# A change to a kernel

A Trainium2 kernel in Tile for eight cores. Each change is traced through the code before it is run; then its result is given, and at the end why.

## The reference

~~~python
import numpy as np
import jax
import jax.numpy as jnp
def _softmax(x, axis=-1):
    return jax.nn.softmax(x, axis=axis)
def _gelu(x):
    return jax.nn.gelu(x, approximate=True)
def _silu(x):
    return jax.nn.silu(x)
def _sigmoid(x):
    return jax.nn.sigmoid(x)
def _layernorm(x, axis=-1, eps=1e-05):
    m = jnp.mean(x, axis=axis, keepdims=True)
    v = jnp.var(x, axis=axis, keepdims=True)
    return (x - m) / jnp.sqrt(v + eps)
def _scatter_add(tgt, idx, src, axis=0):
    return tgt.at[idx].add(src)
def _segment_sum(src, seg, n):
    return jax.ops.segment_sum(src, seg, n)
kernel_name = 'mk_cond_resid_d2_seqx_r8_57bb48'
def setup_float32(seed: int=0):
    np.random.seed(seed)
    _w = jnp.asarray
    def _rec_inputs():
        import jax
        import jax.numpy as jnp
        _rk = jax.random.key(0)
        x = -0.0002071 + 1 * jax.random.normal(jax.random.fold_in(_rk, 1), (128, 32, 128), jnp.float32)
        _lenS = 32 - jax.random.randint(jax.random.fold_in(_rk, 7), (128,), 0, max(1, 32 // 4) + 1, jnp.int32)
        _lenS2 = 32 - jax.random.randint(jax.random.fold_in(_rk, 8), (128,), 0, max(1, 32 // 4) + 1, jnp.int32)
        cond_8 = jax.random.uniform(jax.random.fold_in(_rk, 11), (128, 8), jnp.float32, 0.0, 0.983423)
        return (x, cond_8)
    x, cond_8 = _rec_inputs()
    def _L0_cond_setup():
        import jax, jax.numpy as jnp
        import numpy as np
        R = 16
        ALPHA = 32.0
        SCALING = ALPHA / R
        key = jax.random.key(0)
        ks = jax.random.split(key, 6)
        B, T, C, O, E = (16, 1500, 128, 128, 8)
        x = jax.random.normal(ks[0], (B, T, C), dtype=jnp.float32)
        w = jax.random.uniform(ks[1], (B, E), dtype=jnp.float32)
        W_base = jax.random.normal(ks[2], (O, C), dtype=jnp.float32) * 0.02
        b_base = jax.random.normal(ks[3], (O,), dtype=jnp.float32) * 0.02
        As = jax.random.normal(ks[4], (E, R, C), dtype=jnp.float32) * 0.02
        Bs = jax.random.normal(ks[5], (E, O, R), dtype=jnp.float32) * 0.02
        return {'x': x, 'w': w, 'W_base': W_base, 'b_base': b_base, 'As': As, 'Bs': Bs}
    _L0_cond_all = _L0_cond_setup()
    _L0_cond_in = {k: v for k, v in _L0_cond_all.items() if k in ('W_base', 'b_base', 'As', 'Bs')}
    del _L0_cond_all
    def _L1_cond_setup():
        import jax, jax.numpy as jnp
        import numpy as np
        TOP_K = 2
        NUM_MOE_LAYERS = 12
        def _gemma_mlp(x, gate_w, up_w, down_w):
            g = jnp.einsum('bsh,hi->bsi', x, gate_w)
            u = jnp.einsum('bsh,hi->bsi', x, up_w)
            return jnp.einsum('bsi,ih->bsh', jax.nn.gelu(g, approximate=True) * u, down_w)
        key = jax.random.key(0)
        ks = jax.random.split(key, 8)
        B, S, H, I, E = (32, 32, 128, 512, 8)
        std = 0.02
        return {'x': jax.random.normal(ks[0], (B, S, H), jnp.float32), 'router_logits': jax.random.normal(ks[1], (B, E), jnp.float32), 'skill_gate': jax.random.normal(ks[2], (E, H, I), jnp.float32) * std, 'skill_up': jax.random.normal(ks[3], (E, H, I), jnp.float32) * std, 'skill_down': jax.random.normal(ks[4], (E, I, H), jnp.float32) * std, 'shared_gate': jax.random.normal(ks[5], (H, I), jnp.float32) * std, 'shared_up': jax.random.normal(ks[6], (H, I), jnp.float32) * std, 'shared_down': jax.random.normal(ks[7], (I, H), jnp.float32) * std}
    _L1_cond_all = _L1_cond_setup()
    _L1_cond_in = {k: v for k, v in _L1_cond_all.items() if k in ('skill_gate', 'skill_up', 'skill_down', 'shared_gate', 'shared_up', 'shared_down')}
    del _L1_cond_all
    return {'x': x, 'cond_8': cond_8, 'L0_cond_W_base': _L0_cond_in['W_base'], 'L0_cond_b_base': _L0_cond_in['b_base'], 'L0_cond_As': _L0_cond_in['As'], 'L0_cond_Bs': _L0_cond_in['Bs'], 'L1_cond_skill_gate': _L1_cond_in['skill_gate'], 'L1_cond_skill_up': _L1_cond_in['skill_up'], 'L1_cond_skill_down': _L1_cond_in['skill_down'], 'L1_cond_shared_gate': _L1_cond_in['shared_gate'], 'L1_cond_shared_up': _L1_cond_in['shared_up'], 'L1_cond_shared_down': _L1_cond_in['shared_down']}
def reference_float32(x, cond_8, L0_cond_W_base, L0_cond_b_base, L0_cond_As, L0_cond_Bs, L1_cond_skill_gate, L1_cond_skill_up, L1_cond_skill_down, L1_cond_shared_gate, L1_cond_shared_up, L1_cond_shared_down):
    import jax
    import jax.numpy as jnp
    def _L0_cond_ref(x, w, W_base, b_base, As, Bs):
        import jax, jax.numpy as jnp
        import numpy as np
        R = 16
        ALPHA = 32.0
        SCALING = ALPHA / R
        out = jnp.einsum('btc,oc->bto', x, W_base) + b_base
        h = jnp.einsum('btc,erc->bter', x, As)
        lora = jnp.einsum('bter,eor,be->bto', h, Bs, w)
        return out + lora * SCALING
    def _L1_cond_ref(x, router_logits, skill_gate, skill_up, skill_down, shared_gate, shared_up, shared_down):
        import jax, jax.numpy as jnp
        import numpy as np
        TOP_K = 2
        NUM_MOE_LAYERS = 12
        def _gemma_mlp(x, gate_w, up_w, down_w):
            g = jnp.einsum('bsh,hi->bsi', x, gate_w)
            u = jnp.einsum('bsh,hi->bsi', x, up_w)
            return jnp.einsum('bsi,ih->bsh', jax.nn.gelu(g, approximate=True) * u, down_w)
        B = x.shape[0]
        E = skill_gate.shape[0]
        rw = jax.nn.softmax(router_logits.astype(jnp.float32), axis=-1)
        w, sel = jax.lax.top_k(rw, TOP_K)
        w = w / w.sum(axis=-1, keepdims=True)
        w = w.astype(x.dtype)
        scale = 1.0 / NUM_MOE_LAYERS
        w = scale * w + (1.0 - scale) * jax.lax.stop_gradient(w)
        dense_w = jnp.zeros((B, E), x.dtype).at[jnp.arange(B)[:, None], sel].add(w)
        def step(acc, params):
            g, u, d, we = params
            return (acc + we[:, None, None] * _gemma_mlp(x, g, u, d), None)
        out, _ = jax.lax.scan(step, jnp.zeros_like(x), (skill_gate, skill_up, skill_down, dense_w.T))
        out = out + _gemma_mlp(x, shared_gate, shared_up, shared_down)
        return out
    x = x + _L0_cond_ref(x, cond_8, L0_cond_W_base, L0_cond_b_base, L0_cond_As, L0_cond_Bs)
    x = x + _L1_cond_ref(x, cond_8, L1_cond_skill_gate, L1_cond_skill_up, L1_cond_skill_down, L1_cond_shared_gate, L1_cond_shared_up, L1_cond_shared_down)
    return x
_drawn_inputs = setup_float32
def setup_float32(seed=0):
    import zlib
    import numpy as np
    out = dict(_drawn_inputs(seed))
    spreads = {}
    factors = {'L0_cond_b_base': 2.833,
     'L1_cond_skill_gate': 6.463,
     'L1_cond_skill_up': 6.396,
     'L1_cond_skill_down': 6.392,
     'L1_cond_shared_gate': 4.607,
     'L1_cond_shared_up': 4.525,
     'L1_cond_shared_down': 4.523}
    for name, (base, spread) in spreads.items():
        noise = np.random.default_rng([zlib.crc32(name.encode()), seed]).standard_normal(out[name].shape)
        drawn = base * np.exp(spread * noise) if base else spread * noise
        out[name] = jnp.asarray(drawn.astype(out[name].dtype))
    for name, factor in factors.items():
        out[name] = (out[name] * factor).astype(out[name].dtype)
    return out
def setup_inputs():
    return {k: jnp.asarray(v).astype(jnp.bfloat16) for k, v in setup_float32(0).items()}
def reference(**inputs):
    out = reference_float32(**{k: v.astype(jnp.float32) for k, v in inputs.items()})
    return jax.tree.map(lambda v: v.astype(jnp.bfloat16), out)
~~~

## The kernel

This version passes the check below.

~~~python
from contextlib import ExitStack
import ml_dtypes
import numpy as np
import concourse.bass as bass
import concourse.tile as tile
from concourse import mybir
from concourse.dve_ops import TENSOR_TENSOR_REDUCE
from concourse.libnrt import PhysicalAddress
from concourse.masks import make_identity
from concourse.replica_groups import get_dma_mask_from_physical, logical_to_physical_core_id
BF = mybir.dt.bfloat16
F32 = mybir.dt.float32
I32 = mybir.dt.int32
U32 = mybir.dt.uint32
U16 = mybir.dt.uint16
ACT = mybir.ActivationFunctionType
ALU = mybir.AluOpType
AX = mybir.AxisListType
ET = mybir.EngineType
R8 = ("core_b", "core_a", "hbm")
SLOT = [0, 1, 4, 5, 2, 3, 6, 7]
def input_shard_spec():
    return {"x": (R8, None, None), "cond_8": (R8, None)}
def _table():
    t = np.zeros((16, 321), np.float32)
    t[:, 177:193] = np.eye(16)
    for s in range(16):
        t[s, 0:128] = 16.0 * ((np.arange(128) % 16) == s)
        t[s, 128:144] = s < np.arange(16)
        t[s, 128 + s] = -100.0
        t[s, 144] = s
        t[s, 193:321] = (np.arange(128) // 8) == s
    t[:, 145:153] = np.arange(8)
    t[:, 153:161] = 16 * np.arange(8) + 100
    t[:, 161:177] = np.arange(16) - 100
    return t.astype(ml_dtypes.bfloat16)
def kernel(tc: tile.TileContext, ins: dict, outs: list) -> None:
    nc = tc.nc
    out = outs[0]
    x, cond = ins["x"], ins["cond_8"]
    table = nc.inline_tensor(_table(), name="route_table")
    with (
        tc.sbuf_pool(name="const", bufs=1) as cp,
        tc.sbuf_pool(name="wts", bufs=1) as wp,
        tc.sbuf_pool(name="act", bufs=1) as ap,
        tc.sbuf_pool(name="work", bufs=5) as kp,
        tc.psum_pool(name="pg", bufs=3) as pg,
        tc.psum_pool(name="pu", bufs=3) as pu,
        tc.psum_pool(name="py", bufs=2) as py,
        tc.manual_schedule(),
        ExitStack() as es,
    ):
        xtok = ap.tile([128, 4, 128], BF, name="xtok")
        nc.sync.dma_start(out=xtok[:].rearrange("p j f -> p (j f)"),
                          in_=x[:, :, :].rearrange("s t f -> (s t f)").rearrange("(p f) -> p f", p=128))
        as_ = cp.tile([128, 128], BF, name="as_")
        nc.sync.dma_start(out=as_[:], in_=ins["L0_cond_As"][:, :, :].rearrange("e r c -> (e r) c"))
        cond16 = cp.tile([16, 8], BF, name="cond16")
        nc.scalar.dma_start(out=cond16[:], in_=cond[:, :])
        bs = cp.tile([128, 8, 16], BF, name="bs")
        nc.scalar.dma_start(out=bs[:], in_=ins["L0_cond_Bs"][:, :, :].rearrange("e o r -> o e r"))
        nc.scalar.preload_act_table(ACT.Gelu_apprx_tanh)
        ct = cp.tile([16, 321], BF, name="ct")
        nc.gpsimd.dma_start(out=ct[:], in_=table[:, :])
        wb = cp.tile([128, 128], BF, name="wb")
        nc.gpsimd.dma_start(out=wb[:], in_=ins["L0_cond_W_base"][:, :])
        bb = cp.tile([128, 1], BF, name="bb")
        nc.gpsimd.dma_start(out=bb[:], in_=ins["L0_cond_b_base"][:].rearrange("(p o) -> p o", o=1))
        ident = cp.tile([128, 128], BF, name="ident")
        make_identity(nc, ident[:])
        sg = wp.tile([128, 512], BF, name="sg")
        su = wp.tile([128, 512], BF, name="su")
        sd = wp.tile([128, 4, 128], BF, name="sd")
        WG = [wp.tile([128, 2, 512], BF, name=f"wg{j}") for j in range(4)]
        WU = [wp.tile([128, 2, 512], BF, name=f"wu{j}") for j in range(4)]
        WD = [wp.tile([128, 2, 4, 128], BF, name=f"wd{j}") for j in range(4)]
        def ldg(t, n, j):
            nc.sync.dma_start(out=t[j][:], in_=ins[n][2 * j:2 * j + 2].rearrange("e h i -> h e i"))
        def ldd(j):
            (nc.gpsimd if j == 3 else nc.sync).dma_start(out=WD[j][:].rearrange("p e c h -> p e (c h)"),
                              in_=ins["L1_cond_skill_down"][2 * j:2 * j + 2].rearrange("e (p c) h -> p e (c h)", c=4))
        nc.sync.dma_start(out=sg[:], in_=ins["L1_cond_shared_gate"][:, :])
        ldg(WG, "L1_cond_skill_gate", 0)
        nc.sync.dma_start(out=su[:], in_=ins["L1_cond_shared_up"][:, :])
        ldg(WU, "L1_cond_skill_up", 0)
        ldd(0)
        for j in range(1, 4):
            ldg(WG, "L1_cond_skill_gate", j)
            ldg(WU, "L1_cond_skill_up", j)
            if j < 3:
                ldd(j)
        zz = cp.tile([128, 512], BF, name="zz")
        nc.vector.memset(zz[:], 0.0)
        oneb = cp.tile([16, 128], BF, name="oneb")
        nc.vector.memset(oneb[:], 1.0)
        ci = [cp.tile([128, 2], U16, name=f"ci{b}") for b in range(4)]
        for t in ci[2:]:
            nc.vector.memset(t[:], 0)
        xbuf = ap.tile([128, 1024 + 512 + 1024], BF, name="xbuf")
        nc.gpsimd.memset(xbuf[:, 0:1024].bitcast(F32), 0.0)
        nc.gpsimd.memset(xbuf[:, 1536:2560].bitcast(F32), 0.0)
        nc.gpsimd.dma_start(out=sd[:], in_=ins["L1_cond_shared_down"][:, :].rearrange("(p c) h -> p c h", c=4))
        x1T = xbuf[:, 1024:1536]
        ypad0 = ap.tile([128, 1056], BF, name="ypad0")
        yr = [ap.tile([128, m * 32], BF, name=f"y{b}") for b, m in enumerate((65, 34, 17, 17))]
        ypad1 = ap.tile([128, 1056], BF, name="ypad1")
        nc.vector.memset(ypad0[:].bitcast(F32), 0.0)
        nc.vector.memset(yr[0][:].bitcast(F32), 0.0)
        PIECES = [(1, 1, 0), (4, 2, 0), (2, 2, 0), (6, 2, 0), (1, 1, 1), (4, 2, 1), (2, 2, 1), (6, 2, 1)]
        got = [ap.tile([128, m, 256], BF, name=f"got{s0}{h}") for s0, m, h in PIECES]
        wm = pu.tile([128, 512], F32, name="wm", tag="u")
        def warm(n, w=512):
            for i in range(n):
                nc.tensor.matmul(wm[:, 0:w], lhsT=zz[:, 0:128], rhs=zz[:, 0:w], start=True, stop=True)
        warm(5)
        regs = {}
        for en, vs in ((nc.tensor, (1,)), (nc.scalar, (1,)), (nc.vector, (1,))):
            regs[en.engine] = {v: en.to_reg(v) for v in vs}
        cf = cp.tile([16, 8], F32, name="cf")
        nc.vector.tensor_copy(cf[:], cond16[:])
        crep = cp.tile([16, 8, 16], BF, name="crep")
        nc.vector.tensor_copy(crep[:], cond16[:].unsqueeze(2).to_broadcast([16, 8, 16]))
        m8 = cp.tile([16, 8], F32, name="m8")
        nc.vector.max(out=m8[:], in_=cf[:])
        ix = cp.tile([16, 8], U32, name="ix")
        nc.vector.max_index(out=ix[:], in_max=m8[:], in_values=cf[:])
        tps = [pg.tile([128, 2, 128], BF, name=f"tp{i}", tag="g") for i in range(2)]
        tqa = pg.tile([128, 128], BF, name="tqa", tag="g")
        pr = py.tile([128, 512], F32, name="pr", tag="y")
        main = [py.tile([128, 2, 128], F32, name="main0", tag="y")]
        l0w = [cp.tile([128, 128], BF, name=f"l0w{i}") for i in range(3)]
        xTt = [ap.tile([128, 2, 128], BF, name=f"xT{i}") for i in range(2)]
        xTh = [t[:].rearrange("p j t -> p (j t)") for t in xTt]
        for j in range(2):
            nc.tensor.transpose(tps[0][:, j, :], xtok[:, j, :], ident[:])
        nc.tensor.transpose(tqa[:], as_[:], ident[:])
        for j in range(2):
            nc.tensor.transpose(tps[1][:, j, :], xtok[:, 2 + j, :], ident[:])
        nc.tensor.matmul(pr[:, 16:32], lhsT=crep[:].rearrange("s e r -> s (e r)"), rhs=ident[0:16, 0:16], start=True, stop=True)
        def l0_x(j):
            nc.tensor.matmul(main[0][:, j, :], lhsT=xtok[:, j, :], rhs=ident[:], start=(j == 0), stop=False, skip_group_check=True)
        l0_x(0)
        nc.vector.tensor_copy(xTt[0][:], tps[0][:])
        nc.scalar.copy(l0w[0][:], tqa[:])
        nc.scalar.copy(xTt[1][:], tps[1][:])
        w2 = cp.tile([128, 16], F32, name="w2")
        nc.vector.tensor_scalar_mul(w2[:], pr[:, 16:32], 2.0)
        ixr = cp.tile([16, 2], F32, name="ixr")
        nc.vector.tensor_copy(ixr[:], ix[:, 0:2])
        ixf = cp.tile([16, 2], F32, name="ixf")
        nc.vector.tensor_tensor(out=ixf[:, 0:1], in0=ixr[:, 0:1], in1=ixr[:, 1:2], op=ALU.min)
        nc.vector.tensor_tensor(out=ixf[:, 1:2], in0=ixr[:, 0:1], in1=ixr[:, 1:2], op=ALU.max)
        tqw = pu.tile([128, 128], BF, name="tqw", tag="u")
        ph = [pu.tile([128, 512], F32, name=f"ph{i}", tag="u") for i in range(2)]
        tqb = pg.tile([128, 128], BF, name="tqb", tag="g")
        main.append(pg.tile([128, 2, 128], F32, name="main1", tag="g"))
        for i in range(2):
            nc.tensor.matmul(ph[i][:, 0:256], lhsT=l0w[0][:], rhs=xTh[i], start=True, stop=True)
            if i == 0:
                nc.tensor.transpose(tqw[:], wb[:], ident[:])
                nc.scalar.copy(l0w[1][:], tqw[:])
        l0_x(1)
        nc.tensor.transpose(tqb[:], bs[:].rearrange("o e r -> o (e r)"), ident[:])
        nc.scalar.copy(l0w[2][:], tqb[:])
        hts = [ap.tile([128, 2, 16, 8], BF, name=f"hts{i}") for i in range(2)]
        def lora(i):
            nc.vector.tensor_tensor(out=hts[i][:], in0=ph[i][:, 0:256].rearrange("p (j s t) -> p j s t", j=2, t=8),
                                    in1=w2[:].unsqueeze(1).unsqueeze(3).to_broadcast([128, 2, 16, 8]), op=ALU.mult)
        lora(0)
        lt = cp.tile([16, 2], F32, name="lt")
        mk = cp.tile([16, 2, 8], BF, name="mk")
        nc.vector.tensor_tensor(out=mk[:], in0=ct[:, 145:153].unsqueeze(1).to_broadcast([16, 2, 8]),
                                in1=ixf[:].unsqueeze(2).to_broadcast([16, 2, 8]), op=ALU.is_equal)
        lora(1)
        nc.vector.tensor_tensor(out=lt[:, 0:1], in0=ixr[:, 0:1], in1=ixr[:, 1:2], op=ALU.is_lt)
        mm = cp.tile([16, 8], BF, name="mm")
        nc.gpsimd.tensor_add(mm[:], mk[:, 0, :], mk[:, 1, :])
        d01 = cp.tile([16, 2], F32, name="d01")
        nc.gpsimd.tensor_sub(d01[:, 0:1], m8[:, 0:1], m8[:, 1:2])
        nc.gpsimd.tensor_sub(d01[:, 1:2], m8[:, 1:2], m8[:, 0:1])
        nc.gpsimd.tensor_scalar(out=lt[:, 1:2], in0=lt[:, 0:1], scalar1=2.0, scalar2=-1.0, op0=ALU.mult, op1=ALU.add)
        dd = cp.tile([16, 2], F32, name="dd")
        nc.gpsimd.tensor_scalar(out=dd[:], in0=d01[:], scalar1=lt[:, 1:2], scalar2=None, op0=ALU.mult)
        for i in range(2):
            nc.tensor.matmul(main[i][:].rearrange("p j t -> p (j t)"), lhsT=l0w[1][:], rhs=xTh[i], start=(i == 1), stop=False, skip_group_check=True)
        bbf = cp.tile([128, 1], F32, name="bbf")
        nc.scalar.copy(bbf[:], bb[:])
        x1h = x1T.rearrange("p (t h j) -> p h j t", h=2, j=2)
        def l0_end(i):
            nc.tensor.matmul(main[i][:].rearrange("p j t -> p (j t)"), lhsT=l0w[2][:], rhs=hts[i][:].rearrange("p j s t -> p (j s t)"),
                             start=False, stop=True, skip_group_check=True)
        l0_end(0)
        nc.scalar.activation(out=x1h[:, 0], in_=main[0][:], func=ACT.Identity, bias=bbf[:], scale=1.0)
        th = cp.tile([16, 2], F32, name="th")
        nc.scalar.activation(out=th[:], in_=dd[:], func=ACT.Tanh, scale=0.5)
        wk = cp.tile([16, 3], BF, name="wk")
        nc.gpsimd.tensor_scalar(out=wk[:, 0:2], in0=th[:], scalar1=0.5, scalar2=0.5, op0=ALU.mult, op1=ALU.add)
        w6 = cp.tile([16, 2], F32, name="w6")
        nc.gpsimd.tensor_tensor(out=w6[:], in0=wk[:, 0:2], in1=mk[:, :, 6], op=ALU.mult)
        nc.gpsimd.tensor_add(wk[:, 2:3], w6[:, 0:1], w6[:, 1:2])
        l0_end(1)
        nc.vector.scalar_tensor_tensor(out=x1h[:, 1], in0=main[1][:], scalar=bbf[:], in1=xTt[1][:], op0=ALU.add, op1=ALU.add)
        nc.tensor.matmul(pr[0:16, 0:8], lhsT=ct[:, 128:144], rhs=mm[:], start=True, stop=True)
        nc.tensor.matmul(pr[:, 8:16], lhsT=oneb[:], rhs=mm[:], start=True, stop=True)
        oo = cp.tile([16, 8, 16], BF, name="oo")
        nc.vector.tensor_tensor(out=oo[:], in0=pr[0:16, 0:8].unsqueeze(2).to_broadcast([16, 8, 16]),
                                in1=ct[:, 161:177].unsqueeze(1).to_broadcast([16, 8, 16]), op=ALU.is_equal)
        cnt = cp.tile([1, 8], I32, name="cnt")
        nc.vector.tensor_scalar(out=cnt[:], in0=pr[0:1, 8:16], scalar1=1.0, scalar2=32.0, op0=ALU.max, op1=ALU.mult)
        sr = cp.tile([16, 8], F32, name="sr")
        nc.vector.tensor_add(sr[:], pr[0:16, 0:8], ct[:, 153:161])
        pd = cp.tile([16, 2, 8], F32, name="pd")
        nc.gpsimd.tensor_tensor(out=pd[:], in0=mk[:], in1=sr[:].unsqueeze(1).to_broadcast([16, 2, 8]), op=ALU.mult)
        s6 = cp.tile([16, 1], BF, name="s6")
        nc.gpsimd.tensor_tensor(out=s6[:], in0=mm[:, 6:7], in1=sr[:, 6:7], op=ALU.mult)
        pi = py.tile([128, 256], F32, name="pi", tag="y")
        xl = cp.tile([16, 8], BF, name="xl")
        xi = cp.tile([128, 8], U16, name="xi")
        sl = cp.tile([128, 3], I32, name="sl")
        wt = cp.tile([128, 3], F32, name="wt")
        xs = [ap.tile([128, 2, 16, 32], BF, name=f"xs{j}") for j in range(4)]
        def xgather(j):
            nc.gpsimd.indirect_copy(xs[j][:].rearrange("p e s t -> p (e s t)").bitcast(F32).rearrange("p (n t) -> p n t", t=16),
                                    x1T.bitcast(F32).rearrange("p (s t) -> p s t", t=16), xi[:, 2 * j:2 * j + 2], i_know_this_is_slow=True)
        def lists_x():
            nc.tensor.matmul(pi[:, 0:8], lhsT=ct[:, 0:128], rhs=xl[:], start=True, stop=True)
            nc.tensor.matmul(pi[:, 64:66], lhsT=ct[:, 0:128], rhs=sid[:], start=True, stop=True)
            nc.tensor.matmul(pi[:, 66:67], lhsT=ct[:, 0:128], rhs=s6[:], start=True, stop=True)
            nc.tensor.matmul(pi[:, 32:35], lhsT=ct[:, 193:321], rhs=wk[:], start=True, stop=True)
            nc.vector.tensor_copy(xi[:], pi[:, 0:8])
            nc.vector.tensor_copy(sl[:], pi[:, 64:67])
            for j in range(4):
                xgather(j)
        def lists_clamp():
            nc.gpsimd.tensor_scalar(out=ci[0][:], in0=sl[:, 0:2], scalar1=1024, scalar2=None, op0=ALU.min)
            cm = cp.tile([128, 2], I32, name="cm")
            nc.gpsimd.tensor_scalar(out=cm[:], in0=sl[:, 0:2], scalar1=-1008, scalar2=0, op0=ALU.add, op1=ALU.max)
            nc.gpsimd.tensor_scalar(out=ci[1][:], in0=cm[:], scalar1=528, scalar2=None, op0=ALU.min)
            for b, o in ((2, -1520), (3, -1776)):
                nc.gpsimd.tensor_scalar(out=ci[b][:, 0:1], in0=sl[:, 4 - b:5 - b], scalar1=o, scalar2=0, op0=ALU.add, op1=ALU.max)
        def loads(eng_type):
            _, vals = nc.values_load_multi_w_load_instructions(
                cnt[0:1, 0:8], engines=[eng_type], min_val=1, max_val=512,
                skip_runtime_bounds_check_because="counts are clamped to 1..16 where they are computed")
            return vals
        shp = {}
        def shapes(en):
            one = (regs[en.engine][1],) * 2
            vals = loads(en.engine)
            shp[en.engine] = []
            for e in range(0, 8, 4):
                sr_ = [en.shape_register(e + i) for i in range(4)]
                en.move_shape(sr_, [[(one[0], vals[e + i]), one, one, one] for i in range(4)])
                shp[en.engine].extend(sr_)
        hs = ap.tile([128, 4, 512], BF, name="hs")
        x1v = x1T.rearrange("p (t h j) -> p h j t", h=2, j=2)
        hsv = hs[:].rearrange("p c (t h j) -> p c h j t", h=2, j=2)
        base = {}
        def base_mm(c):
            if c < 0:
                base[0] = py.tile([128, 2, 2, 128], F32, name="base", tag="y")
            for h in range(2):
                for j in range(2):
                    nc.tensor.matmul(base[0][:, h, j, :], lhsT=x1v[:, h, j] if c < 0 else hsv[:, c, h, j], rhs=ident[:] if c < 0 else sd[:, c, :],
                                     start=(c < 0 and h == 0 and j == 0), stop=(c == 3), skip_group_check=True)
        units = [("s", c) for c in range(4)] + [(e, c) for e in range(8) for c in range(4)]
        n = len(units)
        G, U, GE, HH, Y = {}, {}, {}, {}, {}
        def dyn(t, e, en):
            return t.shape_from_register(shp[en.engine][e])
        x1H, hs0 = (t.rearrange("p (t h j) -> p h t j", h=2, j=2) for t in (x1T, hs[:, 0, :]))
        def th2(t):
            return t[:, 0:256].rearrange("p (t j) -> p t j", j=2)
        def mm_gu(i, P, pool, tag, W, ws):
            if i >= n:
                return
            e, c = units[max(i, 0)]
            P[i] = pool.tile([128, 512], F32, name=tag + "_e", tag=tag)
            if i < 1:
                nc.tensor.matmul(th2(P[i]), lhsT=ws[:, bass.ds(0, 128, step=4)], rhs=x1H[:, i + 1], start=True, stop=True)
            elif e == "s":
                nc.tensor.matmul(P[i][:], lhsT=ws[:, bass.ds(c, 128, step=4)], rhs=x1T, start=True, stop=True)
            else:
                nc.tensor.matmul(dyn(P[i][:], e, nc.tensor), lhsT=W[e // 2][:, e % 2, bass.ds(c, 128, step=4)],
                                 rhs=dyn(xs[e // 2][:, e % 2].rearrange("p s t -> p (s t)"), e, nc.tensor), start=True, stop=True)
        def mm_g(i):
            mm_gu(i, G, pg, "g", WG, sg)
        def mm_u(i):
            mm_gu(i, U, pu, "u", WU, su)
        def gelu(i):
            e, c = units[max(i, 0)]
            GE[i] = kp.tile([128, 512], BF, name="ge_e", tag="ge")
            o, v = GE[i][:], G[i][:]
            if i < 1:
                o, v = o[:, 0:256], v[:, 0:256]
            elif e != "s":
                o, v = dyn(o, e, nc.scalar), dyn(v, e, nc.scalar)
            nc.scalar.activation(out=o, in_=v, func=ACT.Gelu_apprx_tanh)
        def mul(i):
            e, c = units[max(i, 0)]
            if i < 1:
                nc.vector.tensor_tensor(out=hs0[:, i + 1], in0=th2(GE[i]), in1=th2(U[i]), op=ALU.mult)
                return
            if e == "s":
                nc.vector.tensor_tensor(out=hs[:, c, :], in0=GE[i][:], in1=U[i][:], op=ALU.mult)
                return
            HH[i] = kp.tile([128, 512], BF, name="hh", tag="hh")
            nc.vector.custom_op(TENSOR_TENSOR_REDUCE, out=dyn(HH[i][:], e, nc.vector), in0=dyn(U[i][:], e, nc.vector),
                                in1=dyn(GE[i][:], e, nc.vector), s0=0.0, s1=1.0)
        def mm_d(i):
            if i < 0 or units[i][0] == "s":
                return
            e, c = units[i]
            if c == 0:
                Y[e] = py.tile([128, 512], F32, name="yps", tag="y")
            nc.tensor.matmul(dyn(Y[e][:], e, nc.tensor), lhsT=WD[e // 2][:, e % 2, c, :], rhs=dyn(HH[i][:], e, nc.tensor), start=(c == 0), stop=(c == 3))
        def yev(e):
            t, o = (yr[0], 512 * e) if e < 4 else (yr[1], 32 + 512 * (e - 4)) if e < 6 else (yr[e - 4], 32)
            nc.scalar.activation(out=dyn(t[:, o:o + 512], e, nc.scalar), in_=dyn(Y[e][:], e, nc.scalar), func=ACT.Identity)
        yg = [ap.tile([128, m, 32], BF, name=f"yg{b}") for b, m in enumerate((32, 32, 17, 17))]
        def ygather(b):
            nc.gpsimd.indirect_copy(yg[b][:].rearrange("p n t -> p (n t)").bitcast(F32).rearrange("p (n t) -> p n t", t=16),
                                    yr[b][:].bitcast(F32).rearrange("p (s t) -> p s t", t=16), ci[b][:], i_know_this_is_slow=True)
        fin = {}
        def combine(b, k, h):
            v = yg[b][:, 0:32 if b < 2 else 16].rearrange("p (k s) (q h j) -> p k h j (s q)", s=16, h=2, j=2)
            if (k, h) not in fin:
                pool, tag = (pu, "u") if k == 1 or k + h == 3 else (pg, "g")
                fin[k, h] = pool.tile([128, 2, 128], F32, name=f"fin{k}{h}", tag=tag)
            for j in range(2):
                nc.tensor.matmul(fin[k, h][:, j, :], lhsT=v[:, k if b < 2 else 0, h, j], rhs=ident[:], start=(b in (0, 2) and j == 0),
                                 stop=(b == (1, 3, 2)[k]), skip_group_check=True)
        mm_g(-1)
        mm_u(-1)
        mm_g(0)
        for e in range(8):
            nc.tensor.matmul(pi[0:16, 16 + e:17 + e], lhsT=oo[:, e, :], rhs=ct[:, 144:145], start=True, stop=True)
        mm_g(1)
        mm_u(0)
        for i in (-1, 0):
            gelu(i)
        mul(-1)
        nc.vector.tensor_copy(xl[:], pi[0:16, 16:24])
        sid = cp.tile([16, 2], BF, name="sid")
        with nc.allow_low_precision(reason="slot ids are integers below 128: exact in bf16"):
            nc.vector.tensor_reduce(out=sid[:], in_=pd[:], axis=AX.X, op=ALU.add)
        mul(0)
        mm_g(2)
        lists_x()
        mm_u(1)
        mm_u(2)
        coll = es.enter_context(tc.collective(replica_groups=[list(range(8))], shared_outs=[t[:] for t in got], sems=8))
        for t in yr[1:] + [ypad1]:
            nc.gpsimd.memset(t[:].bitcast(F32), 0.0)
        lists_clamp()
        ldd(3)
        shapes(nc.tensor)
        bsb = ap.tile([128, 512], F32, name="bsb")
        for i in range(n):
            if i == 3:
                shapes(nc.vector)
            if i == 4:
                shapes(nc.scalar)
            if i:
                gelu(i)
                mul(i)
            if i == 1:
                mm_u(3)
                base_mm(0)
            mm_g(i + 3)
            if i > 1:
                mm_u(i + 2)
            mm_d(i - 1)
            if i >= 11 and i % 4 == 3:
                yev(i // 4 - 2)
            if i == 0:
                base_mm(-1)
            if i in (2, 3, 4):
                base_mm(i - 1)
            if i == 3:
                nc.scalar.copy(wt[:], pi[:, 32:35])
            if i in (7, 9):
                nc.scalar.copy(bsb[:, 128 * (i - 7):128 * (i - 5)], base[0][:, (i - 7) // 2].rearrange("p j f -> p (j f)"))
            if i in (23, 31):
                ygather(i // 31)
            if i >= n - 3:
                combine(*((0, 0, 0), (0, 1, 0), (1, 0, 0))[i - n + 3])
        mm_d(n - 1)
        ygather(2)
        yev(7)
        ygather(3)
        osb = ap.tile([128, 2, 256], BF, name="osb")
        tmp = [ap.tile([128, 256], F32, name=f"tmp{i}") for i in range(6)]
        for b, k, h in ((1, 1, 0), (0, 0, 1), (1, 0, 1), (2, 2, 0), (2, 2, 1), (0, 1, 1), (1, 1, 1), (3, 1, 0), (3, 1, 1)):
            combine(b, k, h)
        def axpy(o, k, h, prev):
            nc.vector.scalar_tensor_tensor(out=o, in0=fin[k, h][:].rearrange("p j f -> p (j f)"), scalar=wt[:, k:k + 1], in1=prev, op0=ALU.mult, op1=ALU.add)
        axpy(tmp[0][:], 0, 0, bsb[:, 0:256])
        axpy(tmp[1][:], 2, 0, tmp[0][:])
        axpy(osb[:, 0, :], 1, 0, tmp[1][:])
        for i, k in ((2, 0), (3, 2)):
            nc.scalar.activation(out=tmp[i][:], in_=fin[k, 1][:].rearrange("p j f -> p (j f)"), func=ACT.Identity, scale=wt[:, k:k + 1])
        nc.gpsimd.tensor_add(tmp[4][:], tmp[2][:], tmp[3][:])
        axpy(tmp[5][:], 1, 1, bsb[:, 256:512])
        nc.vector.tensor_add(osb[:, 1, :], tmp[5][:], tmp[4][:])
        ov = out[:, :, :].rearrange("b t f -> (b t f)").rearrange("(r p h f) -> h p r f", r=8, p=128, h=2)
        for arm in tc.SwitchCoreId([ET.Pool, ET.SP, ET.Activation]):
            rank = arm.logical % 8
            phys = [logical_to_physical_core_id(arm.logical - rank + r, arm.node_id_4) for r in range(8)]
            masks = [get_dma_mask_from_physical(phys[r], phys[0]) for r in range(8)]
            if rank:
                to = PhysicalAddress.from_phys(phys[0])
                for h in range(2):
                    k, s0 = next((k, s0) for k, (s0, m, ph_) in enumerate(PIECES) if ph_ == h and s0 <= SLOT[rank] < s0 + m)
                    coll.remote_dma(got[k][:, SLOT[rank] - s0, :], osb[:, h, :], remote_sem=coll.sems[k], pid=to.pnc, routing_id=to.rid, dma_engine_mask=masks[rank])
            else:
                nc.gpsimd.dma_start(out=ov[0][:, 0], in_=osb[:, 0, :])
                coll.wait_entry_barrier(synchronizes=[])
                for k, (s0, m, h) in enumerate(PIECES):
                    coll.wait_inc(coll.sems[k], sum(masks[r].bit_count() for r in range(1, 8) if s0 <= SLOT[r] < s0 + m), acquire=[got[k][:]])
                    if k == 1:
                        nc.gpsimd.dma_start(out=ov[1][:, 0], in_=osb[:, 1, :])
                    (nc.gpsimd if k == 4 else nc.sync).dma_start(out=ov[h][:, s0:s0 + m], in_=got[k][:])
        es.close()
~~~

## The check

Each version is built for the chip and then run in the instruction-level simulator with its race detector on. The run must end, and the outputs must be finite and agree with the reference within bounds. A version can fail by a data race, a semaphore race, a deadlock, NaN or inf, wrong values, a read of memory that it has not written, or a refusal by the build. The simulator fills memory that was never written with NaN and refuses most reads of bytes that still belong to an earlier tile. Tile gives a tile its slot at its first write; tiles of one tag take their slots in the order in which the code first writes them, while other ready work may be reordered; a deadlock over slots is found when the kernel is built.

## Change 1, to the kernel above

~~~diff
--- before.py
+++ after.py
@@ -350,10 +350,10 @@
         mm_u(1)
         mm_u(2)
         coll = es.enter_context(tc.collective(replica_groups=[list(range(8))], shared_outs=[t[:] for t in got], sems=8))
+        ldd(3)
         for t in yr[1:] + [ypad1]:
             nc.gpsimd.memset(t[:].bitcast(F32), 0.0)
         lists_clamp()
-        ldd(3)
         shapes(nc.tensor)
         bsb = ap.tile([128, 512], F32, name="bsb")
         for i in range(n):
@@ -371,8 +371,8 @@
             if i > 1:
                 mm_u(i + 2)
             mm_d(i - 1)
-            if i >= 11 and i % 4 == 3:
-                yev(i // 4 - 2)
+            if 11 <= i < 28 and i % 4 == 3 or i in (30, 34):
+                yev((i + 1) // 4 - 3)
             if i == 0:
                 base_mm(-1)
             if i in (2, 3, 4):
@@ -381,8 +381,8 @@
                 nc.scalar.copy(wt[:], pi[:, 32:35])
             if i in (7, 9):
                 nc.scalar.copy(bsb[:, 128 * (i - 7):128 * (i - 5)], base[0][:, (i - 7) // 2].rearrange("p j f -> p (j f)"))
-            if i in (23, 31):
-                ygather(i // 31)
+            if i in (23, 30):
+                ygather(i // 30)
             if i >= n - 3:
                 combine(*((0, 0, 0), (0, 1, 0), (1, 0, 0))[i - n + 3])
         mm_d(n - 1)
~~~

### Trace

1. The diff, in order.
 - `ldd(3)` moves ahead of the `yr[1:]`/`ypad1` memsets and `lists_clamp()`. It is a Pool-queue DMA into `WD[3]`.
 - The `yev` guard and index change. This touches the Y tiles (tag "y", `py`, 2 slots), `yr` and the ScalarE order.
 - The second in-loop `ygather` moves from i=31 to i=30, with index `i // 30`. It reads `yr[1]` and `ci[1]` and writes `yg[1]`.

2. `ldd(3)`: does anything use `WD[3]` earlier, or does the DMA need a result from the lines it passes? `WD[3]` has one writer. Its first reader is `mm_d` for e=6, unit 28, issued in iteration 29. The source is an input, and the memsets touch `yr[1..3]` and `ypad1`, while the clamps touch `ci` and `cm`. No bytes are shared, and the matmul gets its dependency from the tile history. The move only starts the load earlier.

3. `ygather` index: 23//30 = 0 and 30//30 = 1, so bands 0 and 1 are still each gathered once. Bands 2 and 3 follow the loop.

4. `yev` by hand, with n = 4 + 32 = 36 and unit i = 4 + 4e + c. The old rule `i // 4 - 2` gave i=11,15,19,23,27,31,35 → 0,1,2,3,4,5,6, then `yev(7)` after the loop. The new rule `(i + 1) // 4 - 3`:
 - i=11: 12//4-3 = 0; i=15: 1; i=19: 2; i=23: 3; i=27: 28//4-3 = 4.
 - i=30: 31//4 = 7, minus 3 = 4.
 - i=34: 35//4 = 8, minus 3 = 5.
 
 The guard parses as `(11 <= i < 28 and i % 4 == 3) or i in (30, 34)`, so 31 and 35 do not fire. The sequence is 0,1,2,3,4,4,5, then 7. Expert 4 is evacuated twice and expert 6 never.

5. Does the second `yev(4)` read a reused bank, or deadlock? Y[6] is first written by `mm_d(28)` in iteration 29, ahead in code of `yev(4)` at i=30. Y[4] is released only after all its accessors, so Y[6] must wait for that second read, or for Y[5], read at i=34. On ScalarE the second `yev(4)` follows `gelu(30)`, whose G[30] comes from `mm_g(30)` in iteration 27, ahead of `mm_d(28)` on TensorE. GE[30] needs GE[25] back, freed by `mul(25)`. Neither needs `mm_d(28)`, so the wait resolves. TensorE stalls a little, but no cycle forms.

6. Y[7] is first written by `mm_d(32)` in iteration 33. Y[6] has no reader, so its last accessor is `mm_d(31)` in iteration 32, already ahead on TensorE. Y[5] is freed by `yev(5)` at i=34, behind `gelu(34)`, whose G[34] is issued in iteration 31. Either slot can come free.

7. What does `ygather(1)` see at i=30? `yr[1]` holds expert 4 at column 32 and expert 5 at column 544. Expert 5's only evacuation is now at i=34, after this gather in code, so Tile orders that write behind the read. The gather therefore takes columns 544 to 1055 as the memset left them: zero, through `for t in yr[1:] + [ypad1]`. `yg[1]` is not gathered again, so `combine(1, k, h)` gets zeros for expert 5.

8. What does `ygather(2)` see? For e=6, `yev` would pick `yr[2]` with offset 32. That call never occurs, so all 17×32 columns remain zero. `combine(2, 2, 0)` and `combine(2, 2, 1)` give zero, and the `axpy` with `wt[:, 2:3]` and the ScalarE scale of `fin[2, 1]` add nothing. Expert 6 is lost entirely.

9. Could this be NaN, an unwritten read or a race instead? Both regions were written by the memset, so the values are finite. The accesses are ordinary tile operands, so the gathers and evacuations are ordered. Both `yev(4)` calls write identical values on one engine. The VectorE and ScalarE operands keep legal spaces, and no buffer grows.

10. Is the loss large enough to matter? The reference sends each of 128 samples to two of eight experts, so about a quarter of the assignments (experts 5 and 6) vanish. The skill weights are scaled by about 6.4 each, so their term is not negligible beside the residual.

11. Weighing: the zeroed contributions follow on every schedule, while the slot waits resolve and the memory reads are initialised. The forecast is finite output that disagrees with the reference for samples routed to experts 5 or 6.

Verdict before the run: it gives wrong values (chance of passing: 2 in 100).

### Result

The version gave wrong values.

~~~text
AssertionError: relative error 4.185722e-01 > 2e-2
assert 0.41857223061426185 < 0.02
~~~

## Trying a fix

Step 4 found this fault: `(i + 1) // 4 - 3` repeats expert 4 and skips 6. Steps 7 and 8 give the lost terms behind relative error 4.185722e-01 against 2e-2. The repair needs 5 at i=30 and 6 at i=34; `i // 4 - 2` gives both under the new guard.

~~~diff
--- before.py
+++ after.py
@@ -373,5 +373,5 @@
             mm_d(i - 1)
             if 11 <= i < 28 and i % 4 == 3 or i in (30, 34):
-                yev((i + 1) // 4 - 3)
+                yev(i // 4 - 2)
             if i == 0:
                 base_mm(-1)
~~~

The calls become 0 to 4, then 5 at i=30, 6 at i=34 and 7 after the loop. Y[5] is complete after `mm_d(27)` in iteration 28, and Y[6] after `mm_d(31)` in iteration 32. `ygather(1)` follows `yev(5)` within iteration 30, so it reads both experts. Each Y slot is released before its next writer needs it. The remaining risk is a second fault in the earlier `ldd(3)`, which shares no bytes with the lines it passes. Chance of passing: 95 in 100.

The patched version passed the check.

The run confirms that the restored index ends the wrong values; the patched version was not run on a chip. The patch cures the fault and gives up no move of the change: the new guard, the gather at i=30 and the earlier `ldd(3)` stay. None of the three was tested alone. Moving the gather instead would not bring expert 6 back. The forecast's "Each Y slot is released before its next writer needs it" claims too much: `Y[1]`, first written by `mm_d(8)` in iteration 9, has to wait for the copy out of `base` that stands after it in that iteration.

## Why change 1 failed

The code decides it: a call that never happens leaves the buffer at its earlier contents, and a gather takes only what stands before it in code. Before the change, `i // 4 - 2` gave each of 0 to 6 once, and `ygather(1)` at i=31 followed `yev(5)` on that trip.

A chip would compute the same wrong output, because the instructions themselves are missing or misplaced.

The trace in hindsight. Step 4 decided it, and steps 7 and 8 carried it to the zeros that are gathered. The result settles the doubt of step 10, that the lost share exceeds the bound, and agrees with step 5 that the second `yev(4)` makes no slot cycle: the run ended with finite values. The patched version has the same moved `ldd(3)` and gather at i=30, so steps 2 and 3 closed rightly.

To carry over. When a change moves the trips on which an indexed evacuation fires, evaluate the index on every firing trip, and check that each index occurs once and ahead of the gather that reads its columns.
